# Attention stage: the two leftover context rows, the bias and residual addition, and the order of work around them on Pool, ScalarE and VectorE

A Trainium2 kernel in raw Bass, reviewed for correctness before it was run.

## The reference

~~~python
import numpy as np
import jax
import jax.numpy as jnp
def _softmax(x, axis=-1):
    return jax.nn.softmax(x, axis=axis)
def _gelu(x):
    return jax.nn.gelu(x, approximate=True)
def _silu(x):
    return jax.nn.silu(x)
def _sigmoid(x):
    return jax.nn.sigmoid(x)
def _layernorm(x, axis=-1, eps=1e-05):
    m = jnp.mean(x, axis=axis, keepdims=True)
    v = jnp.var(x, axis=axis, keepdims=True)
    return (x - m) / jnp.sqrt(v + eps)
def _scatter_add(tgt, idx, src, axis=0):
    return tgt.at[idx].add(src)
def _segment_sum(src, seg, n):
    return jax.ops.segment_sum(src, seg, n)
kernel_name = 'mk_xattn_ffn_d1_seqx_r2_2a6144'
def setup_inputs(seed: int=0):
    np.random.seed(seed)
    _w = jnp.asarray
    def _rec_inputs():
        import jax
        import jax.numpy as jnp
        _rk = jax.random.key(seed)
        x = 0.0002417 + 0.9998 * jax.random.normal(jax.random.fold_in(_rk, 1), (1, 4096, 512), jnp.float32)
        _lenS = 4096 - jax.random.randint(jax.random.fold_in(_rk, 7), (1,), 0, max(1, 4096 // 4) + 1, jnp.int32)
        _lenS2 = 3202 - jax.random.randint(jax.random.fold_in(_rk, 8), (1,), 0, max(1, 3202 // 4) + 1, jnp.int32)
        _ctx_1024P = jax.random.normal(jax.random.fold_in(_rk, 11), (1, 16, 512), jnp.float32)
        _ctx_1024c = jax.random.dirichlet(jax.random.fold_in(_rk, 511), 0.3 * jnp.ones((16,), jnp.float32), (1, 3202))
        _ctx_1024t = jnp.einsum('bsk,bkd->bsd', _ctx_1024c, _ctx_1024P)
        _ctx_1024t = _ctx_1024t * jax.lax.rsqrt(jnp.mean(jnp.square(_ctx_1024t)) + 1e-12) * 0.953939
        ctx_1024 = 7.22013e-05 + 1.00017 * (_ctx_1024t + 0.3 * jax.random.normal(jax.random.fold_in(_rk, 611), (1, 3202, 512), jnp.float32))
        return (x, ctx_1024)
    x, ctx_1024 = _rec_inputs()
    def _L0_xattn_setup():
        import jax, jax.numpy as jnp
        import numpy as np
        D_MODEL = 512
        B, S = (4, 1024)
        key = jax.random.key(seed)
        ks = jax.random.split(key, 10)
        s = 1.0 / np.sqrt(D_MODEL)
        return {'k': jax.random.normal(ks[0], (B, S, D_MODEL), jnp.float32), 'v': jax.random.normal(ks[1], (B, S, D_MODEL), jnp.float32), 'q': jax.random.normal(ks[2], (B, S, D_MODEL), jnp.float32), 'Wk': jax.random.normal(ks[3], (D_MODEL, D_MODEL), jnp.float32) * s, 'Wv': jax.random.normal(ks[4], (D_MODEL, D_MODEL), jnp.float32) * s, 'bv': jnp.zeros((D_MODEL,), jnp.float32), 'Wq': jax.random.normal(ks[5], (D_MODEL, D_MODEL), jnp.float32) * s, 'bq': jnp.zeros((D_MODEL,), jnp.float32), 'Wo': jax.random.normal(ks[6], (D_MODEL, D_MODEL), jnp.float32) * s, 'bo': jnp.zeros((D_MODEL,), jnp.float32)}
    _L0_xattn_all = _L0_xattn_setup()
    _L0_xattn_in = {k: v for k, v in _L0_xattn_all.items() if k in ('Wk', 'Wv', 'bv', 'Wq', 'bq', 'Wo', 'bo')}
    del _L0_xattn_all
    def _L0_ffn_setup():
        import jax, jax.numpy as jnp
        import numpy as np
        E = 16
        K = 2
        LOAD = 1.0
        def _dispatch(xb, pb, cap):
            T, C = xb.shape
            top_k_probs, ei = jax.lax.top_k(pb, K)
            flat = ei.swapaxes(0, 1).ravel()
            one_hot = jax.nn.one_hot(flat, E, dtype=jnp.int32)
            pos = jnp.cumsum(one_hot, axis=0) * one_hot
            pos = pos.reshape(K, T, E).swapaxes(0, 1)
            pos = jnp.max(pos, axis=-1) - 1
            ei2 = flat.reshape(K, T).swapaxes(0, 1)
            xr = jnp.repeat(xb, K, axis=0)
            buf = jnp.zeros((E, cap, C), xb.dtype)
            buf = buf.at[ei2.ravel(), pos.ravel()].set(xr, mode='drop')
            return (top_k_probs, pos, ei2, buf)
        def _collect(eo_b, ei_b, pos_b, tk_b):
            out = eo_b[ei_b, pos_b]
            return jnp.sum(tk_b[..., None] * out, axis=1)
        key = jax.random.key(seed)
        k1, k2, k3, k4, k5 = jax.random.split(key, 5)
        B, T, C, H = (8, 2048, 512, 256)
        n_layer = 12
        x = jax.random.normal(k1, (B, T, C), dtype=jnp.float32)
        w_router = jax.random.normal(k2, (C, E), dtype=jnp.float32) * 0.02
        w_fc = jax.random.normal(k3, (E, C, H), dtype=jnp.float32) * 0.02
        w_gate = jax.random.normal(k4, (E, C, H), dtype=jnp.float32) * 0.02
        w_proj = jax.random.normal(k5, (E, H, C), dtype=jnp.float32) * (0.02 * (2 * n_layer) ** (-0.5))
        return {'x': x, 'w_router': w_router, 'w_fc': w_fc, 'w_gate': w_gate, 'w_proj': w_proj}
    _L0_ffn_all = _L0_ffn_setup()
    _L0_ffn_in = {k: v for k, v in _L0_ffn_all.items() if k in ('w_router', 'w_fc', 'w_gate', 'w_proj')}
    del _L0_ffn_all
    return {'x': x, 'ctx_1024': ctx_1024, 'L0_xattn_Wk': _L0_xattn_in['Wk'], 'L0_xattn_Wv': _L0_xattn_in['Wv'], 'L0_xattn_bv': _L0_xattn_in['bv'], 'L0_xattn_Wq': _L0_xattn_in['Wq'], 'L0_xattn_bq': _L0_xattn_in['bq'], 'L0_xattn_Wo': _L0_xattn_in['Wo'], 'L0_xattn_bo': _L0_xattn_in['bo'], 'L0_ffn_w_router': _L0_ffn_in['w_router'], 'L0_ffn_w_fc': _L0_ffn_in['w_fc'], 'L0_ffn_w_gate': _L0_ffn_in['w_gate'], 'L0_ffn_w_proj': _L0_ffn_in['w_proj']}
def reference(x, ctx_1024, L0_xattn_Wk, L0_xattn_Wv, L0_xattn_bv, L0_xattn_Wq, L0_xattn_bq, L0_xattn_Wo, L0_xattn_bo, L0_ffn_w_router, L0_ffn_w_fc, L0_ffn_w_gate, L0_ffn_w_proj):
    import jax
    import jax.numpy as jnp
    def _L0_xattn_ref(k, v, q, Wk, Wv, bv, Wq, bq, Wo, bo):
        import jax, jax.numpy as jnp
        import numpy as np
        D_MODEL = 512
        B, S = (4, 1024)
        kp = jnp.einsum('bsd,ed->bse', k, Wk)
        vp = jnp.einsum('bsd,ed->bse', v, Wv) + bv
        qp = jnp.einsum('bsd,ed->bse', q, Wq) + bq
        scale = 1.0 / jnp.sqrt(jnp.float32(kp.shape[-1]))
        scores = jnp.einsum('bqd,bkd->bqk', qp, kp) * scale
        probs = jax.nn.softmax(scores, axis=-1)
        ctx = jnp.einsum('bqk,bkd->bqd', probs, vp)
        return jnp.einsum('bqd,ed->bqe', ctx, Wo) + bo
    def _L0_ffn_ref(x, w_router, w_fc, w_gate, w_proj):
        import jax, jax.numpy as jnp
        import numpy as np
        E = 16
        K = 2
        LOAD = 1.0
        def _dispatch(xb, pb, cap):
            T, C = xb.shape
            top_k_probs, ei = jax.lax.top_k(pb, K)
            flat = ei.swapaxes(0, 1).ravel()
            one_hot = jax.nn.one_hot(flat, E, dtype=jnp.int32)
            pos = jnp.cumsum(one_hot, axis=0) * one_hot
            pos = pos.reshape(K, T, E).swapaxes(0, 1)
            pos = jnp.max(pos, axis=-1) - 1
            ei2 = flat.reshape(K, T).swapaxes(0, 1)
            xr = jnp.repeat(xb, K, axis=0)
            buf = jnp.zeros((E, cap, C), xb.dtype)
            buf = buf.at[ei2.ravel(), pos.ravel()].set(xr, mode='drop')
            return (top_k_probs, pos, ei2, buf)
        def _collect(eo_b, ei_b, pos_b, tk_b):
            out = eo_b[ei_b, pos_b]
            return jnp.sum(tk_b[..., None] * out, axis=1)
        B, T, C = x.shape
        cap = int(LOAD * K * max(1, T / E))
        g = jnp.einsum('btc,ce->bte', x, w_router)
        gate_probs = jax.nn.softmax(g, axis=-1)
        top_k_probs, positions, indices, expert_inputs = jax.vmap(lambda xb, pb: _dispatch(xb, pb, cap))(x, gate_probs)
        expert_inputs = jnp.swapaxes(expert_inputs, 0, 1).reshape(E, B * cap, C)
        gg = jnp.einsum('enc,ech->enh', expert_inputs, w_gate)
        h = jnp.einsum('enc,ech->enh', expert_inputs, w_fc)
        h = jax.nn.silu(gg) * h
        o = jnp.einsum('enh,ehc->enc', h, w_proj)
        expert_outputs = jnp.swapaxes(o.reshape(E, B, cap, C), 0, 1)
        y = jax.vmap(_collect)(expert_outputs, indices, positions, top_k_probs)
        return y
    x = x + _L0_xattn_ref(ctx_1024, ctx_1024, _layernorm(x, axis=-1), L0_xattn_Wk, L0_xattn_Wv, L0_xattn_bv, L0_xattn_Wq, L0_xattn_bq, L0_xattn_Wo, L0_xattn_bo)
    x = x + _L0_ffn_ref(_layernorm(x, axis=-1), L0_ffn_w_router, L0_ffn_w_fc, L0_ffn_w_gate, L0_ffn_w_proj)
    return x
_drawn_inputs = setup_inputs
def setup_inputs(seed=0):
    import zlib
    import numpy as np
    out = dict(_drawn_inputs(seed))
    spreads = {'L0_xattn_bv': (0.0, 0.1), 'L0_xattn_bq': (0.0, 0.362), 'L0_xattn_bo': (0.0, 0.1)}
    factors = {'L0_ffn_w_router': 8.0, 'L0_ffn_w_fc': 8.0, 'L0_ffn_w_gate': 8.0, 'L0_ffn_w_proj': 8.0}
    for name, (base, spread) in spreads.items():
        noise = np.random.default_rng([zlib.crc32(name.encode()), seed]).standard_normal(out[name].shape)
        drawn = base * np.exp(spread * noise) if base else spread * noise
        out[name] = jnp.asarray(drawn.astype(out[name].dtype))
    for name, factor in factors.items():
        out[name] = (out[name] * factor).astype(out[name].dtype)
    return out
~~~

## The kernel before

This version passed the check below.

Parts that the change does not touch are left out, as marked.

~~~python
from contextlib import ExitStack
import concourse.bass as bass
from concourse import mybir
ALU = mybir.AluOpType
ACT = mybir.ActivationFunctionType
AX_X = mybir.AxisListType.X
F32, F16, BF16, I32 = mybir.dt.float32, mybir.dt.float16, mybir.dt.bfloat16, mybir.dt.int32
P = 128
EPS = 1e-5
XN_S = 2.0 ** 10
W_S = 2.0 ** 10
CTX_S = 2.0 ** 7
PR_LN = 15
H_S = 2.0 ** 4
OV_S = 2.0 ** 10
LAST_S = 2.0 ** 2
LN2 = 0.6931471805599453
def three_passes(pe, out, stationary, moving, first, last):
    s_hi, s_lo = stationary
    m_hi, m_lo = moving
    pe.matmul(out, s_hi, m_hi, start=first, stop=False)
    pe.matmul(out, s_hi, m_lo, start=False, stop=False)
    return pe.matmul(out, s_lo, m_hi, start=False, stop=last)
def build(nc, x, ctx_in, Wk, Wv, bv, Wq, bq, Wo, bo, w_router, w_fc, w_gate, w_proj, out):
    _, T, D = x.shape
    S = ctx_in.shape[1]
    E, _, H = w_fc.shape
    KT = D // P
    NT = T // P
    G4 = 4
    NK = S // P
    TAIL = S - NK * P
    CAP = 2 * T // E
    SM = float(D) ** -0.5
# ... lines 35 to 38 left out
    Y_PAD = T
    Y_LAST = T + CAP
    y_dram = nc.dram_tensor("y_dram", [T + CAP + E, D], F32, kind="Internal").ap()
    rows_dram = nc.dram_tensor("rows_dram", [T, 2 * D], F16, kind="Internal").ap()
    blocks_q = nc.dram_tensor("blocks_q", [P, 2 * D], F16, kind="Internal").ap()
    blocks_r = nc.dram_tensor("blocks_r", [P, 2 * D], F16, kind="Internal").ap()
    TW = 8
    tbl_dram = nc.dram_tensor("tbl_dram", [2 * E * CAP, TW], F32, kind="Internal").ap()
    with ExitStack() as whole:
        def sem(name):
            return whole.enter_context(nc.semaphore(name))
        def sb(name, shape, dt, ctx=whole):
            return ctx.enter_context(nc.sbuf_tensor(name, shape, dt))
# ... lines 52 to 56 left out
        PP = sb("PP", [P, NT, 2], F32)
# ... lines 58 to 67 left out
        with ExitStack() as attn:
            S_PAD = -(-S // 16) * 16
# ... lines 70 to 82 left out
def setup(nc, v):
# ... lines 84 to 91 left out
    NC = NK // G4
    assert NK == G4 * NC + 1
    with ExitStack() as c:
# ... lines 95 to 125 left out
        NB = 6
        bank = [c.enter_context(nc.psum_tensor(f"bank{i}", [P, 512], F32)) for i in range(NB)]
        turn = [c.enter_context(nc.psum_tensor(f"turn{i}", [P, 2 * D], F16)) for i in range(2)]
# ... lines 129 to 162 left out
        with nc.Block() as block:
# ... lines 164 to 212 left out
            def _(act):
# ... lines 214 to 217 left out
                def ctx_high(n):
                    act.wait_ge(s_c[n % G4], 16 * (n // G4 + 2))
                    if n >= 2:
                        act.wait_ge(t_pe, job["c", n - 2] + 1)
                    act.activation(c16[:, n % 2, 0:D], c_raw[:, n % G4, :], ACT.Copy, scale=CTX_S).then_inc(c_hi, 1)
                def query_high(t):
                    if t:
                        act.wait_ge(t_pe, job["x", 0] + 1)
                    act.wait_ge(xs_ready, t + 1)
                    act.activation(q16[:, 0:D], xqs[:], ACT.Copy, scale=XN_S).then_inc(x_hi, 1)
                def item_high(n, kind, j, cols=512):
                    i = at[n, kind, j]
                    act.wait_ge(i_pe, i + 1)
                    out = kT[:, j, 512 * n:512 * n + cols] if kind == "k" else vv[:, G4 * n + j, 0, :]
                    act.activation(out, item_bank(i)[:, 0:cols], ACT.Copy, scale=1.0 / W_S).then_inc(i_hi, 1)
                def turned(kind, n):
                    i = job[kind, n]
# ... lines 235 to 237 left out
                    act.activation(turned_to(kind, n), turn[0][:].rearrange("p (q c) -> p q c", c=P),
                                   ACT.Copy).then_inc(t_act, 1)
                act.wait_ge(s_const, 5)
                act.activation(ident16[:], ident[:], ACT.Copy).then_inc(id_rdy, 1)
                for u in range(KT):
                    act.wait_ge(wo_pe, u + 1)
                    act.activation(woT[:, u, :], bank[u][:], ACT.Copy).then_inc(wo_sb, 1)
                act.wait_ge(tl_t, 1)
                act.activation(cT_tail[:, 0:KT, :], bank[3][:, 0:KT * TAIL].rearrange("p (t c) -> p t c", c=TAIL),
                               ACT.Copy, scale=CTX_S).then_inc(tl_hi, 1)
                for u in range(KT):
                    act.wait_ge(w_pe, u + 1)
                    act.activation(g_w[:, u, 0, :], g_bank[u][:], ACT.Copy, scale=W_S).then_inc(w_hi, 1)
                    if u == 0:
                        ctx_high(0)
# ... lines 253 to 256 left out
                for u in range(KT):
                    act.wait_ge(w_pe, KT + u + 1)
                    act.activation(m_w[:, u, 0, :], m_bank[u][:], ACT.Copy, scale=W_S).then_inc(w_hi, 1)
                turned("c", 2)
                act.wait_ge(bo_pe, 1)
                act.activation(bo_row[:], bo_bank[:], ACT.Copy).then_inc(bo_done, 1)
                for i in range(TAIL):
                    act.wait_ge(vt_pe, i + 1)
                    act.activation(v_tail[:, i, :], vt_bank[i][:], ACT.Copy, scale=1.0 / W_S).then_inc(vt_out, 1)
                for n in range(NC):
                    late = None
# ... lines 268 to 289 left out
            def _(dve):
# ... lines 291 to 331 left out
                for k in range(KT):
                    dve.tensor_scalar(w_q[:, k, :], w_q[:, k, :], wq_m[:, k:k + 1], None, ALU.add).then_inc(wq_rdy, 1)
                dve.wait_ge(tl_hi, 1)
                dve.scalar_tensor_tensor(out=cT_tail[:, KT:2 * KT, :],
# ... lines 336 to 338 left out
                def query(t, k):
                    if k == 0:
# ... lines 341 to 344 left out
                        dve.drain()
                        dve.tensor_scalar(var_e[:], mv[:, 1:2], EPS, None, ALU.add).then_inc(ve_ready, 1)
                    if k == 1:
                        dve.wait_ge(rstd_ready, t + 1)
# ... lines 349 to 499 left out
def attend(nc, v):
# ... lines 501 to 504 left out
    D, S, KT, NT, NK, TAIL, E, CAP, SM = (v[n] for n in ("D", "S", "KT", "NT", "NK", "TAIL", "E", "CAP", "SM"))
    ident, nhalf, bo_row = (v[n] for n in ("ident", "nhalf", "bo_row"))
    kT, vv, v_tail = v["kT"], v["vv"], v["v_tail"]
    qt, q_in, xq, xqs, q16, xrT = v["qt"], v["q_in"], v["xq"], v["xqs"], v["q16"], v["xrT"]
    raw_g, raw_f, raw_p, wg_in, wf_in, wp_in = (v[n] for n in ("raw_g", "raw_f", "raw_p", "wg_in", "wf_in", "wp_in"))
    w_gate, w_fc, w_proj, ident16, id_rdy = (v[n] for n in ("w_gate", "w_fc", "w_proj", "ident16", "id_rdy"))
    R12, PP, P12, OH2, tot1 = (v[n] for n in ("R12", "PP", "P12", "OH2", "tot1"))
    CH = 4
    NCH = -(-NK // CH)
    chunk = [(CH * c, min(CH * (c + 1), NK)) for c in range(NCH)]
    groups = ((0, 2 * CH), (2 * CH, 4 * CH), (4 * CH, NK))
    NG = len(groups)
    SKIP = float(1 << 20)
    BL = 32
    NB = P // BL
# ... lines 520 to 522 left out
    with ExitStack() as c_:
        def buf(name, shape, dt):
            return sb(name, shape, dt, c_)
        s_T = [buf(f"s_T{b}", [P, NK, P], F32) for b in range(2)]
        pT = [buf(f"pT{b}", [P, 2, NK, P], F16) for b in range(2)]
        rm = buf("rm", [P, CH, P], F32)
        rm1 = buf("rm1", [P, P], F32)
        mx = buf("mx", [P, 1], F32)
        diag = buf("diag", [P, P], F32)
        m_b = buf("m_b", [P, P], F32)
        ones_f = buf("ones_f", [P, P], F32)
        e_bias = buf("e_bias", [P, 1], F32)
        s_tail = buf("s_tail", [P, TAIL], F32)
        p_tail = buf("p_tail", [P, TAIL], F32)
        p_rel = buf("p_rel", [P, TAIL], F32)
        v_rel = buf("v_rel", [P, TAIL, D], F32)
        neg_mean = buf("neg_mean", [P, 1], F32)
        mr_q = buf("mr_q", [P, 1], F32)
        sum4 = buf("sum4", [P, CH, P], F32)
        sum1 = buf("sum1", [P, P], F32)
        rs_v = buf("rs_v", [P, 1], F32)
        rinv = buf("rinv", [P, 1], F32)
        x_in = buf("x_in", [P, D], F32)
        xb = buf("xb", [P, D], F32)
        x1 = buf("x1", [P, D], F32)
        xs2 = buf("xs2", [P, D], F32)
        row16 = buf("row16", [P, 2 * D], F16)
        q_bl = buf("q_bl", [P, 2 * D], F16)
        w_r16 = buf("w_r16", [P, KT, 2, E], F16)
        st6 = buf("st6b", [P, 6], F32)
        mv = buf("mvb", [P, 2], F32)
# ... lines 554 to 585 left out
        sc = [c_.enter_context(nc.psum_tensor(f"sc{i}", [P, 512], F32)) for i in range(3)]
        acc = c_.enter_context(nc.psum_tensor("acc", [P, 512], F32))
        ps_m = c_.enter_context(nc.psum_tensor("ps_m", [P, 512], F32))
        ps_x = c_.enter_context(nc.psum_tensor("ps_x", [P, 512], F32))
        ps_y = c_.enter_context(nc.psum_tensor("ps_y", [P, 512], F32))
        turn = c_.enter_context(nc.psum_tensor("turn", [P, 2 * KT, P], F16))
        a_const = sem("a_const")
        a_wr = sem("a_wr")
        sc_pe = sem("sc_pe")
        sc_cp = sem("sc_cp")
        rm_rdy, mx_pe, dg_rdy, mb_pe, mb_rdy = sem("rm_rdy"), sem("mx_pe"), sem("dg_rdy"), sem("mb_pe"), sem("mb_rdy")
        st_rdy, pt_rdy = sem("st_rdy"), sem("pt_rdy")
        sub_rdy, ex_rdy = sem("sub_rdy"), sem("ex_rdy")
        p_hi, p_lo = sem("p_hi"), sem("p_lo")
        pv_part = sem("pv_part")
        sum_rdy, rs_pe = sem("sum_rdy"), sem("rs_pe")
        r_pe, r_in = sem("r_pe"), sem("r_in")
        qb_rdy, qb_out = sem("qb_rdy"), sem("qb_out")
        rinv_rdy, vr_rdy = sem("rinv_rdy"), sem("vr_rdy")
        x_ld = sem("x_ld")
        xb_rdy = sem("xb_rdy")
        x1_rdy = sem("x1_rdy")
        x1_out = sem("x1_out")
        mv_rdy = sem("mv_rdy")
        rs_rdy = sem("rs_rdy")
        xs_rdy = sem("xs_rdy")
        xs_hi = sem("xs_hi")
        xs_lo = sem("xs_lo")
        wr_hi = sem("wr_hi")
        wr_lo = sem("wr_lo")
        lg_pe = sem("lg_pe")
        oh_rdy = sem("oh_rdy")
        rx_done = sem("rx_done")
        pos_pe = sem("pos_pe")
# ... lines 620 to 629 left out
        with nc.Block() as block:
            @block.sync
            def _(sp):
# ... lines 633 to 635 left out
                def load_x(t):
                    sp.dma_start(x_in[:], x_t[bass.ds(t, 1)].rearrange("a p c -> p (a c)")).then_inc(x_ld, 16)
                def store_x1(t):
                    sp.wait_ge(x1_rdy, t + 1)
                    sp.dma_start(y_dram[bass.ds(P * t, P), :], x1[:]).then_inc(x1_out, 16)
                def store_rows(t):
                    sp.wait_ge(xs_lo, t + 1)
# ... lines 643 to 657 left out
                sp.dma_start(raw_p[:], w_proj[0].rearrange("(k p) d -> p k d", p=P)).then_inc(wp_in, 16)
                def step(t, post, more_x, more_q, turn_q):
                    if post:
                        store_x1(t - 1)
# ... lines 662 to 666 left out
                    if more_x:
                        sp.wait_ge(xb_rdy, t + 1)
                        load_x(t + 1)
                step(0, False, True, True, True)
# ... lines 671 to 682 left out
            def _(pool):
# ... lines 684 to 688 left out
                pool.memset(off[:, 0:1], float(E * CAP)).then_inc(a_const, 1)
                pool.memset(off[:, 1:2], float(2 * E * CAP + CAP - 1)).then_inc(a_const, 1)
                pool.iota(rev[:], [[-1, E]], base=E, channel_multiplier=0,
                          allow_small_or_imprecise_dtypes=True).then_inc(a_const, 1)
                pool.memset(tok[:], 0.0).then_inc(a_const, 1)
                pool.iota(tok_all[:], [[P, NT], [0, 2]], base=0, channel_multiplier=1,
                          allow_small_or_imprecise_dtypes=True).then_inc(a_const, 1)
                pool.memset(ones_f[:], 1.0).then_inc(a_const, 1)
                pool.memset(e_bias[:], PR_LN * LN2).then_inc(a_const, 1)
                pool.wait_ge(a_const, 12)
                pool.affine_select(out=before[:], in_=before[:], compare_op=ALU.is_gt, fill=0.0, base=0,
                                   pattern=[[1, P]], channel_multiplier=-1).then_inc(a_const, 1)
                def add_bias(t):
                    pool.wait_ge(x_ld, 16 * (t + 1))
                    wait_for(pool, x1_rdy, t)
                    pool.tensor_tensor(xb[:], x_in[:], bo_row[:], ALU.add)
                    for i in range(TAIL):
                        pool.drain()
                        pool.wait_ge(vr_rdy, TAIL * t + i + 1)
                        added = pool.tensor_tensor(xb[:], xb[:], v_rel[:, i, :], ALU.add)
                    added.then_inc(xb_rdy, 1)
                def deviation(t):
                    pool.wait_ge(mv_rdy, t + 1)
                    pool.tensor_tensor(rstd[:], var_e[:], nhalf[:], ALU.pow).then_inc(rs_rdy, 1)
                def scatter(t):
                    wait_for(pool, scat, 32 * t)
                    pool.wait_ge(idx_rdy, t + 1)
                    pool.tensor_tensor(idf[:], ia[:], ic[:], ALU.add)
                    pool.tensor_copy(tok[:, :, 0], tok_all[:, bass.ds(t, 1), :].rearrange("p a k -> p (a k)"))
                    pool.tensor_copy(tok[:, :, 1], P12[:, bass.ds(t, 1), :].rearrange("p a k -> p (a k)"))
                    pool.drain()
                    pool.tensor_copy(idx[:], idf[:])
                    pool.drain()
                    for k in range(2):
                        pool.indirect_dma_start(tbl_dram, bass.IndirectOffsetOnAxis(ap=idx[:, k:k + 1], axis=0),
                                                tok[:, k, :], None, bounds_check=2 * E * CAP - 1,
# ... lines 725 to 732 left out
                def sums(t, h):
                    for c in range(1, NCH):
                        a, b = chunk[c]
                        pool.wait_ge(ex_rdy, NG * t + group_of(a) + 1)
                        before_it = s_T[h][:, 0:CH, :] if c == 1 else sum4[:, 0:b - a, :]
                        pool.tensor_tensor(sum4[:, 0:b - a, :], before_it, s_T[h][:, a:b, :], ALU.add)
                        pool.drain()
                    pool.tensor_tensor(sum4[:, 0:2, :], sum4[:, 0:2, :], sum4[:, 2:4, :], ALU.add)
                    pool.drain()
                    wait_for(pool, rs_pe, t)
                    pool.tensor_tensor(sum1[:], sum4[:, 0, :], sum4[:, 1, :], ALU.add).then_inc(sum_rdy, 1)
                def step(t, h, post, more, more_q, placed=True):
                    if post:
                        deviation(t - 1)
                    if more_q:
                        deviation_q(t + 2)
                    if post and placed:
                        scatter(t - 2)
                    if more:
                        sums(t + 1, 1 - h)
                    add_bias(t)
                sums(0, 0)
                step(0, 0, False, True, True)
                step(1, 1, True, True, True, False)
                with pool.Fori(1, NT // 2 - 1) as m:
                    for h in range(2):
                        step(2 * m + h, h, True, True, True)
                step(NT - 2, 0, True, True, False)
                step(NT - 1, 1, True, False, False)
                scatter(NT - 2)
                deviation(NT - 1)
                scatter(NT - 1)
                pool.wait_ge(scat, 32 * NT)
            @block.scalar
            def _(act):
                def copied(t, h, c):
                    a, b = chunk[c]
                    act.wait_ge(sc_pe, NCH * t + c + 1)
                    if not isinstance(t, int) or t > 1:
                        act.wait_ge(p_lo, NG * (t - 2) + group_of(a) + 1)
                        act.wait_ge(sum_rdy, t - 1)
                    act.activation(s_T[h][:, a:b, :].rearrange("p k c -> p (k c)"), sc[c % 3][:, 0:(b - a) * P],
                                   ACT.Copy).then_inc(sc_cp, 1)
                def tail_exp(t):
                    act.wait_ge(st_rdy, t + 1)
                    wait_for(act, rinv_rdy, t)
                    act.activation(p_tail[:], s_tail[:], ACT.Exp, bias=e_bias[:], scale=SM / (XN_S * CTX_S)).then_inc(pt_rdy, 1)
                def exponentials(t, h, g):
                    a, b = groups[g]
                    act.wait_ge(sub_rdy, NG * t + g + 1)
                    act.activation(s_T[h][:, a:b, :], s_T[h][:, a:b, :], ACT.Exp, bias=e_bias[:],
                                   scale=SM / (XN_S * CTX_S)).then_inc(ex_rdy, 1)
                def high(t, h, g):
                    a, b = groups[g]
                    act.wait_ge(ex_rdy, NG * t + g + 1)
                    if not isinstance(t, int) or t > 1:
                        act.wait_ge(pv_part, NG * (t - 2) + g + 1)
                    act.activation(pT[h][:, 0, a:b, :], s_T[h][:, a:b, :], ACT.Copy).then_inc(p_hi, 1)
                def rows_high(t):
                    act.wait_ge(mv_rdy, t + 1)
                    wait_for(act, r_pe, t)
                    act.activation(xs2[:], x1[:], ACT.Identity, bias=neg_mean[:]).then_inc(xs_rdy, 1)
                    act.wait_ge(xs_rdy, t + 1)
                    act.wait_ge(rs_rdy, t + 1)
                    wait_for(act, r_out, 16 * t)
                    act.activation(row16[:, 0:D], xs2[:], ACT.Copy, scale=rstd[:]).then_inc(xs_hi, 1)
                def tail_values(t):
                    act.wait_ge(rinv_rdy, t + 1)
                    wait_for(act, xb_rdy, t)
                    for i in range(TAIL):
                        act.activation(v_rel[:, i, :], v_tail[:, i, :], ACT.Copy, scale=p_rel[:, i:i + 1]).then_inc(vr_rdy, 1)
                def rows_turned(t):
                    act.wait_ge(r_pe, t + 1)
                    wait_for(act, lg_pe, t)
                    act.activation(xrT[:], turn[:], ACT.Copy).then_inc(r_in, 1)
                def router_sum(t):
                    act.wait_ge(oh_rdy, t + 1)
                    act.activation(rex[:], lg[:], ACT.Exp, bias=negm[:],
                                   accum_out=s_exp[:])
                    act.activation(e_two[:], m12[:, 1:2], ACT.Exp, bias=negm[:]).then_inc(rx_done, 1)
                def query_high(t):
                    act.wait_ge(q_rstd, t - 1)
                    wait_for(act, qb_rdy, t - 2)
                    act.activation(xqs[:], xq[:], ACT.Identity, bias=shift_q[:], scale=rstd_q[:]).then_inc(q_xs, 1)
                    act.wait_ge(q_xs, t - 1)
                    act.activation(q16[:, 0:D], xqs[:], ACT.Copy, scale=XN_S).then_inc(q_hi, 1)
                def step(t, h, post, more, more_q, copies=True, placed=True):
                    for c in range(NCH if more and copies else 0):
                        copied(t + 1, 1 - h, c)
                        if c == 3 and post and placed:
                            router_sum(t - 2)
                        if c == 2 and post:
                            rows_high(t - 1)
                        if c == 4 and more_q:
                            query_high(t + 2)
                    if post and not more:
                        router_sum(t - 2)
                        rows_high(t - 1)
                        tail_values(t)
                    if more:
                        tail_values(t)
                        tail_exp(t + 1)
                        exponentials(t + 1, 1 - h, 0)
                        exponentials(t + 1, 1 - h, 1)
                        high(t + 1, 1 - h, 0)
                    if post:
                        rows_turned(t - 1)
                    if more:
                        exponentials(t + 1, 1 - h, 2)
                        high(t + 1, 1 - h, 1)
                    if post and not more:
                        router_sum(t - 1)
                    if more:
                        high(t + 1, 1 - h, 2)
                act.wait_ge(a_wr, 16)
                act.activation(w_r16[:, :, 0, :], w_r[:], ACT.Copy, scale=W_S).then_inc(wr_hi, 1)
                act.wait_ge(a_const, 13)
                for c in range(NCH):
                    copied(0, 0, c)
                for c in range(3):
                    copied(1, 1, c)
                tail_exp(0)
# ... lines 855 to 877 left out
            def _(dve):
# ... lines 879 to 904 left out
                def low(t, h, g):
                    a, b = groups[g]
                    dve.wait_ge(p_hi, NG * t + g + 1)
                    dve.tensor_tensor(pT[h][:, 1, a:b, :], s_T[h][:, a:b, :], pT[h][:, 0, a:b, :], ALU.subtract).then_inc(p_lo, 1)
                def inverse(t):
                    dve.wait_ge(pt_rdy, t + 1)
                    dve.tensor_tensor(rs_v[:], p_tail[:, 0:1], p_tail[:, 1:2], ALU.add)
                    dve.drain()
                    dve.wait_ge(rs_pe, t + 1)
                    dve.tensor_tensor(rs_v[:], ps_y[:, P:P + 1], rs_v[:], ALU.add)
                    dve.drain()
                    dve.tensor_scalar(rs_v[:], rs_v[:], CTX_S, None, ALU.mult)
                    dve.drain()
                    dve.reciprocal(rinv[:], rs_v[:])
                    dve.drain()
                    wait_for(dve, vr_rdy, TAIL * t)
                    dve.tensor_scalar(p_rel[:], p_tail[:], rinv[:], None, ALU.mult).then_inc(rinv_rdy, 1)
                def residual(t):
                    dve.wait_ge(pv_part, NG * (t + 1))
                    dve.wait_ge(xb_rdy, t + 1)
                    wait_for(dve, x1_out, 16 * t)
                    wait_for(dve, xs_rdy, t)
                    dve.scalar_tensor_tensor(out=x1[:], in0=acc[:], scalar=rinv[:], in1=xb[:],
                                             op0=ALU.mult, op1=ALU.add).then_inc(x1_rdy, 1)
                    dve.drain()
                    dve.bn_stats(st6[:], x1[:])
                    dve.drain()
                    dve.bn_aggr(mv[:], st6[:])
                    dve.drain()
                    dve.tensor_scalar(neg_mean[:], mv[:, 0:1], -1.0, None, ALU.mult)
                    dve.tensor_scalar(var_e[:], mv[:, 1:2], EPS, XN_S ** -2, ALU.add, ALU.mult).then_inc(mv_rdy, 1)
                def rows_low(t):
                    dve.wait_ge(xs_hi, t + 1)
                    dve.scalar_tensor_tensor(out=row16[:, D:2 * D], in0=xs2[:], scalar=rstd[:], in1=row16[:, 0:D],
                                             op0=ALU.mult, op1=ALU.subtract).then_inc(xs_lo, 1)
                def query_blocks(t):
                    dve.transpose(q_bl[:], q16[:]).then_inc(qb_rdy, 1)
                def choose(k, logits):
# ... lines 943 to 950 left out
                def route(t):
# ... lines 952 to 955 left out
                    dve.scalar_tensor_tensor(out=lg[:], in0=ps_m[:, E:2 * E], scalar=1.0 / (XN_S * W_S), in1=lg2[:],
                                             op0=ALU.mult, op1=ALU.add)
                    dve.drain()
                    choose(0, lg)
# ... lines 960 to 966 left out
                def place(t):
# ... lines 968 to 985 left out
                    dve.drain()
                    dve.tensor_tensor(ia[:], ia[:], ib[:], ALU.add).then_inc(idx_rdy, 1)
                def query(t, c):
                    if c == 3:
# ... lines 990 to 994 left out
                        dve.drain()
                        dve.tensor_scalar(var_q[:], mv_q[:, 1:2], EPS, None, ALU.add).then_inc(q_var, 1)
                    if c == 5:
                        dve.wait_ge(q_hi, t - 1)
                        dve.scalar_tensor_tensor(out=q16[:, D:2 * D], in0=xqs[:], scalar=XN_S, in1=q16[:, 0:D],
                                                 op0=ALU.mult, op1=ALU.subtract).then_inc(q_lo, 1)
                def step(t, h, post, more, more_q, placed=True):
                    if post:
                        residual(t - 1)
                    for c in range(NCH if more else 0):
                        maximum(t + 1, 1 - h, c)
                        if c == 0 and post and placed:
                            route(t - 2)
                        if c == 5 and post and placed:
                            place(t - 2)
                        if c == 2 and post:
                                rows_low(t - 1)
                        if more_q:
                            query(t + 2, c)
                    if not more:
                        route(t - 2)
                        place(t - 2)
                        rows_low(t - 1)
                    inverse(t)
                    if more:
                        shift(t + 1, 1 - h, more_q)
                    if not more:
                        route(t - 1)
                    for g in range(NG if more else 0):
                        low(t + 1, 1 - h, g)
                dve.wait_ge(wr_hi, 1)
                dve.scalar_tensor_tensor(out=w_r16[:, :, 1, :], in0=w_r[:], scalar=W_S, in1=w_r16[:, :, 0, :],
                                         op0=ALU.mult, op1=ALU.subtract).then_inc(wr_lo, 1)
                dve.wait_ge(a_const, 13)
                for c in range(NCH):
                    maximum(0, 0, c)
                shift(0, 0, False)
                for c in range(NCH):
                    maximum(1, 1, c)
                    query(2, c)
                    if c > 3:
                        low(0, 0, c - 4)
                inverse(0)
                shift(1, 1, True)
                for g in range(NG):
                    low(1, 1, g)
                step(1, 1, True, True, True, False)
                with dve.Fori(1, NT // 2 - 1) as m:
                    for h in range(2):
                        step(2 * m + h, h, True, True, True)
                step(NT - 2, 0, True, True, False)
                step(NT - 1, 1, True, False, False)
                place(NT - 2)
                residual(NT - 1)
                rows_low(NT - 1)
                route(NT - 1)
                place(NT - 1)
                dve.wait_ge(tot_pe, 1)
                dve.tensor_copy(tot1[:], ps_y[:, 0:E])
            @block.tensor
            def _(pe):
                def query_of(t):
                    return xrT if isinstance(t, int) and t == 1 else qt
                def scores(t, c):
                    a, b = chunk[c]
# ... lines 1060 to 1078 left out
                def spread(t):
                    pe.wait_ge(dg_rdy, t + 1)
                    wait_for(pe, rinv_rdy, t)
                    pe.matmul(ps_y[:, 0:P], ones_f[:], diag[:], start=True, stop=True).then_inc(mb_pe, 1)
                def row_sum(t):
# ... lines 1084 to 1086 left out
                def rows_T(t):
# ... lines 1088 to 1091 left out
                    last.then_inc(r_pe, 1)
                def times_values(t, h, post, more):
                    wait_for(pe, x1_rdy, t)
                    ends = [b - 1 for a, b in groups]
                    for k in range(NK):
                        for g, (a, b) in enumerate(groups):
                            if k == a:
                                pe.wait_ge(p_lo, NG * t + g + 1)
                        last = three_passes(pe, acc[:], (pT[h][:, 0, k, :], pT[h][:, 1, k, :]),
                                            (vv[:, k, 0, :], vv[:, k, 1, :]), k == 0, k == NK - 1)
                        if k in ends:
                            last.then_inc(pv_part, 1)
                        if k == 0:
                            row_sum(t)
# ... lines 1106 to 1125 left out
                def places(t):
                    pe.wait_ge(oh_rdy, t + 1)
                    pe.matmul(ps_m[:, 0:2 * E], before[:], oh[:].rearrange("p k e -> p (k e)"), start=True, stop=False)
                    pe.matmul(ps_m[:, 0:2 * E], ones_b[:], acc_oh[:].rearrange("p k e -> p (k e)"),
                              start=False, stop=True).then_inc(pos_pe, 1)
                def step(t, h, post, more, placed=True):
                    for c in range(NCH if more else 0):
                        scores(t + 1, c)
# ... lines 1134 to 1165 left out
def experts(nc, v):
# ... lines 1167 to 1170 left out
    D, KT, NT, E, CAP, H = (v[n] for n in ("D", "KT", "NT", "E", "CAP", "H"))
    raw_g, raw_f, raw_p, wg_in, wf_in, wp_in = (v[n] for n in ("raw_g", "raw_f", "raw_p", "wg_in", "wf_in", "wp_in"))
    R12, PP, P12, OH2, tot1 = (v[n] for n in ("R12", "PP", "P12", "OH2", "tot1"))
    J = CAP // P
    HT = H // P
    PER = 2
    Q = 32
    assert E <= Q
    NY = NT // PER
    with ExitStack() as c_:
# ... lines 1181 to 1217 left out
        pg = [c_.enter_context(nc.psum_tensor(f"pg{i}", [P, 512], F32)) for i in range(4)]
        po = [c_.enter_context(nc.psum_tensor(f"po{i}", [P, 512], F32)) for i in range(2)]
        tp = [c_.enter_context(nc.psum_tensor(f"tp{i}", [P, 2 * KT * P], F16)) for i in range(2)]
# ... lines 1221 to 1247 left out
        with nc.Block() as block:
# ... lines 1249 to 1285 left out
            def _(pool):
# ... lines 1287 to 1292 left out
                def gather(e):
                    wait_for(pool, tp_pe, J * (e - 1))
                    for j in range(J):
                        pool.indirect_dma_start(rows[:, e % 2, 2 * D * j:2 * D * (j + 1)], None, rows_dram,
                                                bass.IndirectOffsetOnAxis(ap=gidx[:, e, j:j + 1], axis=0),
                                                bounds_check=T - 1, oob_is_err=False).then_inc(g0_in[j] if e == 0 else g_in[e % 2], 16)
                def scatter(e):
                    for j in range(J):
                        wait_for(pool, o_out[j], 16 * e)
                    for j in range(J):
                        pool.wait_ge(o_ev, J * e + j + 1)
                        pool.indirect_dma_start(y_dram, bass.IndirectOffsetOnAxis(ap=sidx[:, e, j:j + 1], axis=0),
                                                o_sb[:, e % 2, j, :], None, bounds_check=Y_LAST + E - 1, oob_is_err=True,
                                                compute_op=ALU.add).then_inc(o_out[j], 16)
                pool.memset(w_3[:], 0.0).then_inc(q_zero, 1)
                pool.memset(last_o[:], 0.0).then_inc(q_zero, 1)
# ... lines 1309 to 1317 left out
            def _(act):
                def gf_high(e, b):
                    wait_for(act, u_pe, 4 * (e - 1))
                    act.wait_ge(wg_in, 16 * (e + 1))
                    act.activation(wg[:, b, :, 0, :], raw_g[:], ACT.Copy, scale=W_S).then_inc(wgh, 1)
                    act.wait_ge(wf_in, 16 * (e + 1))
                    act.activation(wf[:, b, :, 0, :], raw_f[:], ACT.Copy, scale=W_S).then_inc(wgh, 1)
                def p_high(e, b):
                    wait_for(act, o_pe, J * (e - 1))
                    act.wait_ge(wp_in, 16 * (e + 1))
                    act.activation(wp[:, b, :, 0, :], raw_p[:], ACT.Copy, scale=W_S).then_inc(wph, 1)
                def gate_tanh(e, h):
                    act.wait_ge(u_pe, 4 * e + 2 * h + 1)
                    wait_for(act, h_rdy, 2 * e)
                    act.activation(th[:, h, :], pg[2 * h][:], ACT.Tanh, scale=0.5 / (XN_S * W_S)).then_inc(th_rdy, 1)
                def rows_T(e, j, b):
                    act.wait_ge(tp_pe, J * e + j + 1)
                    act.activation(xT[:, b, j].rearrange("p h k c -> p (h k c)"), tp[j % 2][:],
                                   ACT.Copy).then_inc(xt_act, 1)
                def out_rows(e, j, b, bank=None):
                    act.wait_ge(p_rdy, e + 1)
                    act.wait_ge(o_pe, J * e + j + 1)
                    wait_for(act, o_out[j], 16 * (e - 1))
                    act.activation(o_sb[:, b, j, :], (bank or po[j % 2])[:], ACT.Copy, scale=p_now[:, b, j:j + 1]).then_inc(o_ev, 1)
                gf_high(0, 0)
                rows_T(0, 0, 0)
# ... lines 1344 to 1374 left out
                for i in range(NT // 8):
                    act.wait_ge(wt_pe, i + 1)
                    act.activation(wT[:, 8 * i:8 * (i + 1), :], tp[i % 2][0:3 * Q, :].rearrange("e (n c) -> e n c", c=P),
                                   ACT.Copy).then_inc(wt_sb, 1)
                act.wait_ge(last_in, 48)
                act.activation(last_h[:], last_o[:], ACT.Copy, scale=LAST_S).then_inc(last_hi, 1)
                act.wait_ge(last_hi, 1)
                for i in (0, 2):
                    act.activation(last_3[Q * i:Q * (i + 1), :], last_h[Q * i:Q * (i + 1), :], ACT.Copy).then_inc(last_hi, 1)
                for n in range(NY):
                    act.wait_ge(y_add, PER * (n + 1))
# ... lines 1386 to 1389 left out
            def _(dve):
# ... lines 1391 to 1508 left out
                for t in range(NT):
# ... lines 1510 to 1512 left out
                    dve.scalar_tensor_tensor(out=y_sb[:, t, :], in0=pg[t % 4][:], scalar=1.0 / (OV_S * LAST_S),
                                             in1=y_sb[:, t, :], op0=ALU.mult, op1=ALU.add).then_inc(y_add, 1)
            @block.tensor
            def _(pe):
# ... lines 1517 to 1603 left out
_INS = ["x", "ctx_1024", "L0_xattn_Wk", "L0_xattn_Wv", "L0_xattn_bv", "L0_xattn_Wq", "L0_xattn_bq", "L0_xattn_Wo",
        "L0_xattn_bo", "L0_ffn_w_router", "L0_ffn_w_fc", "L0_ffn_w_gate", "L0_ffn_w_proj"]
def kernel(**inputs):
# ... lines 1607 to 1612 left out
    for name in _INS:
        a = _np.ascontiguousarray(inputs[name])
        arrays[f"in_{name}_dram"] = a
        args.append(nc.dram_tensor(f"in_{name}_dram", a.shape, _mybir.dt.from_np(a.dtype), kind="ExternalInput").ap())
    out = nc.dram_tensor("out_0_dram", inputs["x"].shape, _mybir.dt.float32, kind="ExternalOutput").ap()
# ... lines 1618 to 1621 left out
~~~

## The change

The two context rows that do not fill a 128-row tile used to be weighted on ScalarE into `v_rel` and added into `xb` on Pool. They now go straight into `x1` on VectorE as two fused multiply-adds, so `v_rel`, `vr_rdy` and a ScalarE-to-Pool handoff disappear. Pool only adds the output bias to the input row and does so before its exponential sums. ScalarE copies the turned rows out of PSUM ahead of the next tile's exponentials, and `residual` only adds the scaled accumulator.

~~~diff
--- before.py
+++ after.py
@@ -534,9 +534,8 @@
         e_bias = buf("e_bias", [P, 1], F32)
         s_tail = buf("s_tail", [P, TAIL], F32)
         p_tail = buf("p_tail", [P, TAIL], F32)
         p_rel = buf("p_rel", [P, TAIL], F32)
-        v_rel = buf("v_rel", [P, TAIL, D], F32)
         neg_mean = buf("neg_mean", [P, 1], F32)
         mr_q = buf("mr_q", [P, 1], F32)
         sum4 = buf("sum4", [P, CH, P], F32)
         sum1 = buf("sum1", [P, P], F32)
@@ -600,9 +599,9 @@
         pv_part = sem("pv_part")
         sum_rdy, rs_pe = sem("sum_rdy"), sem("rs_pe")
         r_pe, r_in = sem("r_pe"), sem("r_in")
         qb_rdy, qb_out = sem("qb_rdy"), sem("qb_out")
-        rinv_rdy, vr_rdy = sem("rinv_rdy"), sem("vr_rdy")
+        rinv_rdy = sem("rinv_rdy")
         x_ld = sem("x_ld")
         xb_rdy = sem("xb_rdy")
         x1_rdy = sem("x1_rdy")
         x1_out = sem("x1_out")
@@ -700,14 +699,9 @@
                                    pattern=[[1, P]], channel_multiplier=-1).then_inc(a_const, 1)
                 def add_bias(t):
                     pool.wait_ge(x_ld, 16 * (t + 1))
                     wait_for(pool, x1_rdy, t)
-                    pool.tensor_tensor(xb[:], x_in[:], bo_row[:], ALU.add)
-                    for i in range(TAIL):
-                        pool.drain()
-                        pool.wait_ge(vr_rdy, TAIL * t + i + 1)
-                        added = pool.tensor_tensor(xb[:], xb[:], v_rel[:, i, :], ALU.add)
-                    added.then_inc(xb_rdy, 1)
+                    pool.tensor_tensor(xb[:], x_in[:], bo_row[:], ALU.add).then_inc(xb_rdy, 1)
                 def deviation(t):
                     pool.wait_ge(mv_rdy, t + 1)
                     pool.tensor_tensor(rstd[:], var_e[:], nhalf[:], ALU.pow).then_inc(rs_rdy, 1)
                 def scatter(t):
@@ -747,11 +741,11 @@
                     if more_q:
                         deviation_q(t + 2)
                     if post and placed:
                         scatter(t - 2)
+                    add_bias(t)
                     if more:
                         sums(t + 1, 1 - h)
-                    add_bias(t)
                 sums(0, 0)
                 step(0, 0, False, True, True)
                 step(1, 1, True, True, True, False)
                 with pool.Fori(1, NT // 2 - 1) as m:
@@ -795,13 +789,8 @@
                     act.wait_ge(xs_rdy, t + 1)
                     act.wait_ge(rs_rdy, t + 1)
                     wait_for(act, r_out, 16 * t)
                     act.activation(row16[:, 0:D], xs2[:], ACT.Copy, scale=rstd[:]).then_inc(xs_hi, 1)
-                def tail_values(t):
-                    act.wait_ge(rinv_rdy, t + 1)
-                    wait_for(act, xb_rdy, t)
-                    for i in range(TAIL):
-                        act.activation(v_rel[:, i, :], v_tail[:, i, :], ACT.Copy, scale=p_rel[:, i:i + 1]).then_inc(vr_rdy, 1)
                 def rows_turned(t):
                     act.wait_ge(r_pe, t + 1)
                     wait_for(act, lg_pe, t)
                     act.activation(xrT[:], turn[:], ACT.Copy).then_inc(r_in, 1)
@@ -827,17 +816,15 @@
                             query_high(t + 2)
                     if post and not more:
                         router_sum(t - 2)
                         rows_high(t - 1)
-                        tail_values(t)
+                    if post:
+                        rows_turned(t - 1)
                     if more:
-                        tail_values(t)
                         tail_exp(t + 1)
                         exponentials(t + 1, 1 - h, 0)
                         exponentials(t + 1, 1 - h, 1)
                         high(t + 1, 1 - h, 0)
-                    if post:
-                        rows_turned(t - 1)
                     if more:
                         exponentials(t + 1, 1 - h, 2)
                         high(t + 1, 1 - h, 1)
                     if post and not more:
@@ -916,16 +903,21 @@
                     dve.tensor_scalar(rs_v[:], rs_v[:], CTX_S, None, ALU.mult)
                     dve.drain()
                     dve.reciprocal(rinv[:], rs_v[:])
                     dve.drain()
-                    wait_for(dve, vr_rdy, TAIL * t)
                     dve.tensor_scalar(p_rel[:], p_tail[:], rinv[:], None, ALU.mult).then_inc(rinv_rdy, 1)
-                def residual(t):
-                    dve.wait_ge(pv_part, NG * (t + 1))
+                def tails(t):
+                    dve.drain()
                     dve.wait_ge(xb_rdy, t + 1)
                     wait_for(dve, x1_out, 16 * t)
                     wait_for(dve, xs_rdy, t)
-                    dve.scalar_tensor_tensor(out=x1[:], in0=acc[:], scalar=rinv[:], in1=xb[:],
+                    for i in range(TAIL):
+                        dve.scalar_tensor_tensor(out=x1[:], in0=v_tail[:, i, :], scalar=p_rel[:, i:i + 1],
+                                                 in1=x1[:] if i else xb[:], op0=ALU.mult, op1=ALU.add)
+                        dve.drain()
+                def residual(t):
+                    dve.wait_ge(pv_part, NG * (t + 1))
+                    dve.scalar_tensor_tensor(out=x1[:], in0=acc[:], scalar=rinv[:], in1=x1[:],
                                              op0=ALU.mult, op1=ALU.add).then_inc(x1_rdy, 1)
                     dve.drain()
                     dve.bn_stats(st6[:], x1[:])
                     dve.drain()
@@ -1017,8 +1009,9 @@
                         rows_low(t - 1)
                     inverse(t)
                     if more:
                         shift(t + 1, 1 - h, more_q)
+                    tails(t)
                     if not more:
                         route(t - 1)
                     for g in range(NG if more else 0):
                         low(t + 1, 1 - h, g)
@@ -1035,8 +1028,9 @@
                     if c > 3:
                         low(0, 0, c - 4)
                 inverse(0)
                 shift(1, 1, True)
+                tails(0)
                 for g in range(NG):
                     low(1, 1, g)
                 step(1, 1, True, True, True, False)
                 with dve.Fori(1, NT // 2 - 1) as m:
~~~

## The check

The check is the build for the chip, then a run in the instruction-level simulator with its race detector on. The run must end, and the outputs must be finite and agree with the reference within bounds. The ways it can end:

A. it passes
B. a data race: two accesses to the same memory (SBUF, PSUM or DRAM) that nothing orders, a PSUM bank conflict among them
C. a semaphore race: a wait that different increments can meet, or an increment or clear that is not ordered with a wait and can change what the wait sees
D. deadlock or hang: instructions wait on each other for ever, whether the build finds the cycle, the simulator stops, or the run times out
E. NaN or inf turns up in an output or on the way
F. wrong values: finite, but they differ from the reference by more than the check allows
G. a read of memory that was never written or still holds another tile's data, or an access out of bounds
H. the build refuses the kernel: no space, an operand or instruction that the hardware rules do not allow, or a check of the builder such as low-precision accumulation
I. the chip stops the program with an error

## The review, before the run

NK is 25, TAIL 2, NCH 7, NG 3 and NT 32. In step t, VectorE runs residual(t-1), maximum(t+1), inverse(t), shift(t+1), tails(t), low(t+1).

**x1, now written one step earlier.** Tile t-1 has three readers.
- The store is covered by `wait_for(dve, x1_out, 16 * t)`. Only t stores can have been issued by then, so the count is exact.
- ScalarE's `xs2` copy is covered by `wait_for(dve, xs_rdy, t)`.
- `bn_stats` is on the same engine and drained.

Each pass in `tails` ends with `dve.drain()`, so residual(t) reads finished data. The in-place operand has the same access pattern as the output.

**xb.** Pool writes it and `tails` reads it after `xb_rdy >= t + 1`. The next add_bias(t+1) waits for `x1_rdy >= t + 1`, which residual(t) raises after tails(t). There is one increment per tile, as before. `x_in` is reloaded only after `xb_rdy`.

**p_rel, rinv, p_tail.** `p_rel` is now private to VectorE. `tails` opens with a drain after inverse(t), and tails(t-1) drained before the next overwrite. tail_exp(t+1) still waits for `rinv_rdy >= t + 1`, so `p_tail` is protected.

**v_tail.** ScalarE wrote it during setup. VectorE passes `dve.wait_ge(wr_hi, 1)` first, and ScalarE raises that in its later attend block.

**Deadlock.**
- tails(t) needs add_bias(t), which follows deviation(t-1), deviation_q(t+2) and scatter(t-2) on Pool. Their producers (residual, the query at c=3, place at c=5) all precede tails(t) on VectorE.
- `x_ld` for tile t comes from sync step t-1, after `xb_rdy >= t`.
- store_x1(t-1) opens sync step t.
- `xs_rdy` comes from ScalarE at c=2.
- In the last step, rows_low(t-1) and inverse(t) precede tails, and Pool reaches add_bias(NT-1) without needing anything after it.
- tails(0) has its own call, matched by Pool's step 0.

**rows_turned moved ahead of the exponentials.** It waits for rows_T(t-1) on TensorE. What TensorE does before that needs p_lo and sum_rdy of tile t, plus scores of tile t+1. None of the visible waits needs exponentials(t+1), so no cycle forms. `xrT` is protected by `lg_pe`, and its use as the query of tile 1 precedes rows_T(0) on TensorE.

**Least trusted: the implied order on `ps_m`.** place(t-2) reads the bank and logits(t-1) overwrites it. The old chain ran place, inverse, `rinv_rdy` or `sub_rdy`, ScalarE, `r_in`, logits. The early rows_turned removes it.
- With `more`, the old version could only run if spread(t+1) stood before logits(t-1) on TensorE; otherwise `r_in` would have waited on `sub_rdy` for ever. spread(t+1) has `wait_for(pe, rinv_rdy, t)`, which becomes `>= t + 1`. inverse(t) follows place(t-2), so the order survives.
- Without `more`, VectorE runs place(t-2) before rows_low(t-1), and rows_T needs those rows.

**Other implied orders.**
- `ia`/`ic` reuse: scatter(t-3) still precedes add_bias(t-1) on Pool, and tails(t-1) waits for it before place(t-2).
- `xb_rdy` no longer implies sums(t+1). s_T reuse has its own `sum_rdy` wait in `copied`, and sum1 has `rs_pe`.
- After its load, sync next waits on `x1_rdy`.

**Operands and space.** All inputs are SBUF tiles starting at partition 0, the scalar is [P, 1], and the Trainium skill's VectorE page allows that form. SBUF use falls by 4 KiB per partition. PSUM still has eight banks, with `turn` exactly 2 KiB. No visible reference to `v_rel`, `vr_rdy` or `tail_values` remains.

**Numerics.** The sum keeps its terms and scale: `p_rel` contains rinv with CTX_S, as before. Bias, the two tail rows and the accumulator are still added in that order in fp32.

Chances: A 90, B 4, C 1, D 3, E 0.3, F 0.7, G 0.3, H 0.5, I 0.2.
Forecast: A.

## The result

The version passed the check. It also gave the right result on a Trainium2 chip.

## An earlier try

An earlier version of this change failed with a data race:

~~~text
RaceCondition: Single-core race (core 0)
READ(p_rel) without proper synchronization with prior op WRITE(p_rel) which is DVE instruction #1983, but this READ is only synchronized with DVE instructions through #1982.
Prior Instruction I-3348 : DVE TensorScalarPtr out=[dt.float32@p_rel_set:[[2, 128], [1, 2]]] in=[dt.float32@p_tail_set:[[2, 128], [1, 2]], dt.float32@rinv_set:[[1, 128], [1, 1]]] op0=AluOpType.mult reverse0=False op1=AluOpType.bypass reverse1=False apply_transpose=False is_tensor_scalar_addr=False is_scalar_tensor_tensor=False is_tensor_tensor_scan=False negate_second_output=False  update:S[rinv_rdy]++1
Current Instruction I-3352 : DVE TensorScalarPtr wait:S[xs_rdy]>=31 out=[dt.float32@x1_set:[[512, 128], [1, 512]]] in=[dt.float32@v_tail_set:[[1024, 128], [1, 512]], dt.float32@p_rel_set:[[2, 128], [1, 1]], dt.float32@xb_set:[[512, 128], [1, 512]]] op0=AluOpType.mult reverse0=False op1=AluOpType.add reverse1=False apply_transpose=False is_tensor_scalar_addr=False is_scalar_tensor_tensor=True is_tensor_tensor_scan=False negate_second_output=False 
~~~

From that version to this one:

~~~diff
--- before.py
+++ after.py
@@ -900,18 +900,19 @@
                     dve.wait_ge(rs_pe, t + 1)
                     dve.tensor_tensor(rs_v[:], ps_y[:, P:P + 1], rs_v[:], ALU.add)
                     dve.drain()
                     dve.tensor_scalar(rs_v[:], rs_v[:], CTX_S, None, ALU.mult)
                     dve.drain()
                     dve.reciprocal(rinv[:], rs_v[:])
                     dve.drain()
                     dve.tensor_scalar(p_rel[:], p_tail[:], rinv[:], None, ALU.mult).then_inc(rinv_rdy, 1)
                 def tails(t):
+                    dve.drain()
                     dve.wait_ge(xb_rdy, t + 1)
                     wait_for(dve, x1_out, 16 * t)
                     wait_for(dve, xs_rdy, t)
                     for i in range(TAIL):
                         dve.scalar_tensor_tensor(out=x1[:], in0=v_tail[:, i, :], scalar=p_rel[:, i:i + 1],
                                                  in1=x1[:] if i else xb[:], op0=ALU.mult, op1=ALU.add)
                         dve.drain()
                 def residual(t):
                     dve.wait_ge(pv_part, NG * (t + 1))
~~~

## Why

NT is 4096 / 128 = 32. The changed code depends on four places.

**`p_rel` on VectorE, the place the earlier try decides.** `inverse(t)` ends with the multiply that writes `p_rel` and raises `rinv_rdy`. `tails(t)` reads `p_rel[:, i:i + 1]` as its scalar. Before the change the reader was `tail_values` on ScalarE, which waited with `act.wait_ge(rinv_rdy, t + 1)`. Moving the reader to VectorE dropped that wait. None of the three waits in `tails` replaces it. `xb_rdy` comes from an `add_bias` that no longer depends on `p_rel`, and `x1_out` and `xs_rdy` concern tile t - 1.

The earlier try lacked only `dve.drain()` at the head of `tails`. It was reported as a READ of `p_rel` against the multiply before it. The reading instruction carries `wait:S[xs_rdy]>=31` and reads `xb`, so it is pass i = 0 of `tails(31)`, called from `step(NT - 1, 1, True, False, False)`. There `more` is False, so `shift(t + 1, 1 - h, more_q)` is skipped and `tails` directly follows `inverse`. No race was reported for the calls before it, where `shift` stands between the two. The body of `shift` is left out, so it is an inference that `shift` ordered them there. The added drain covers every call.

**`x1` as a running sum.** It is now written in step t, a step earlier than before. The store of tile t - 1 is covered by `wait_for(dve, x1_out, 16 * t)` and the `xs2` copy by `wait_for(dve, xs_rdy, t)`. `bn_stats` is on the same engine and is followed by a drain. Each pass of the loop ends with `dve.drain()`, so the second pass and `residual(t)` read finished data. Had the two waits stayed in `residual`, `tails(t)` could have overwritten rows still being stored (not run).

**`xb` and the position of `add_bias`.** Pool raises `xb_rdy` once per tile and `tails(t)` waits for t + 1. The next `add_bias(t + 1)` waits for `x1_rdy` at t + 1, raised by `residual(t)` after `tails(t)` has drained. On VectorE `shift(t + 1)` stands before `tails(t)`; on Pool `add_bias(t)` now stands before `sums(t + 1)`. Reversing both would close a cycle. `tails(t)` would wait for `add_bias(t)`, held behind `sums(t + 1)`. That waits for `ex_rdy`, which needs `sub_rdy`, taken here to come from the `shift(t + 1)` now behind `tails(t)`. This was not run.

**Cross-engine reads and order.** VectorE now reads `v_tail`, which ScalarE wrote in setup. It first passes `dve.wait_ge(wr_hi, 1)`, raised by ScalarE's later block. `rows_turned(t - 1)` now precedes the exponentials of t + 1; the run ended, so no cycle formed. `p_tail` is still guarded in `tail_exp` by `wait_for(act, rinv_rdy, t)`.

**Numerics.** The bias, the two tail rows and the scaled accumulator are added in the same order in fp32 as before, and `p_rel` holds the same product.

The runs do not settle which line orders `place(t - 2)` and the next write of `ps_m`. Much of the TensorE code is left out, and the pass shows only that no race was found there.

## On a chip

This version gave the right result on a Trainium2 chip, so little is left open for these inputs. The try without the drain has no chip result shown; the Trainium skill's VectorE page measures a [P, 1] statistic used as the next operation's scalar being read stale when no semaphore separates them, and its PSUM page says a drain waits for the engine to go fully idle. Whether the three waits in `tails` would have hidden the stale read on a chip rests on nothing shown.

## The review in hindsight

The forecast of A was right. The step that decided it is "`tails` opens with a drain after inverse(t)", which closes exactly the fault of the earlier try.

The weak point is emphasis. That drain got half a sentence, while "Least trusted" went to `ps_m`, where no run shows any trouble. The review listed the order of step t with shift(t+1) between inverse(t) and tails(t). It did not note that `if more:` removes `shift` in the last step, where, of what stands between the write and the read, the drain alone orders them. Following `step(NT - 1, 1, True, False, False)` through VectorE would have shown which line carried the weight.

The checks on `x1`, `xb`, the `add_bias` order and the numerics agree with the pass.

## What to carry to other kernels

When a consumer moves onto the engine of its producer, the semaphore wait that ordered them usually goes away, and program order alone does not replace it: look, between the write and the read, for a drain or a wait on a semaphore that the write itself raises; waits on other semaphores, such as the three in `tails`, need not order them. Check this in every variant of the step, above all the last one, where an `if more:` may remove the instructions that stood between. When an accumulation starts earlier in a buffer, move the waits that protect the previous tile's readers to the new first write.
